# Gather pacing on GpSimd in the expert-choice phase and the order of ScalarE work inside the attention loop

A Trainium2 kernel in raw Bass, reviewed for correctness before it was run.

## The reference

~~~python
import numpy as np
import jax
import jax.numpy as jnp
def _softmax(x, axis=-1):
    return jax.nn.softmax(x, axis=axis)
def _gelu(x):
    return jax.nn.gelu(x, approximate=True)
def _silu(x):
    return jax.nn.silu(x)
def _sigmoid(x):
    return jax.nn.sigmoid(x)
def _layernorm(x, axis=-1, eps=1e-05):
    m = jnp.mean(x, axis=axis, keepdims=True)
    v = jnp.var(x, axis=axis, keepdims=True)
    return (x - m) / jnp.sqrt(v + eps)
def _scatter_add(tgt, idx, src, axis=0):
    return tgt.at[idx].add(src)
def _segment_sum(src, seg, n):
    return jax.ops.segment_sum(src, seg, n)
kernel_name = 'mk_audio_tower_d2_tok_audfeat512_r4_c8bde2'
def setup_inputs(seed: int=0):
    np.random.seed(seed)
    _w = jnp.asarray
    def _rec_inputs():
        import jax
        import jax.numpy as jnp
        _rk = jax.random.key(seed)
        x = 3.78913e-05 + 1.00016 * jax.random.normal(jax.random.fold_in(_rk, 1), (16, 750, 64), jnp.float32)
        return x
    x = _rec_inputs()
    def _L0_tok_setup():
        import jax, jax.numpy as jnp
        import numpy as np
        CONTEXT = 5
        DILATION = 1
        EPS = 1e-05
        key = jax.random.key(seed)
        k1, k2, k3 = jax.random.split(key, 3)
        B, T, D, O = (64, 500, 64, 128)
        x = jax.random.normal(k1, (B, T, D), dtype=jnp.float32)
        K = D * CONTEXT
        W = jax.random.normal(k2, (O, K), dtype=jnp.float32) / np.sqrt(K).astype(np.float32)
        b = jax.random.normal(k3, (O,), dtype=jnp.float32) * 0.01
        gamma = jnp.ones((O,), dtype=jnp.float32)
        beta = jnp.zeros((O,), dtype=jnp.float32)
        return {'x': x, 'W': W, 'b': b, 'gamma': gamma, 'beta': beta}
    _L0_tok_all = _L0_tok_setup()
    _L0_tok_in = {k: v for k, v in _L0_tok_all.items() if k in ('W', 'b', 'gamma', 'beta')}
    del _L0_tok_all
    def _L0_attn_setup():
        import jax, jax.numpy as jnp
        import numpy as np
        N, T, C = (8, 512, 128)
        key = jax.random.key(seed)
        ks = jax.random.split(key, 7)
        s = 1.0 / np.sqrt(C)
        return {'x': jax.random.normal(ks[0], (N, T, C), dtype=jnp.float32), 'Wg': jax.random.uniform(ks[1], (3 * C, C), jnp.float32, -s, s), 'bg': jax.random.uniform(ks[2], (3 * C,), jnp.float32, -s, s), 'Wlr': jax.random.uniform(ks[3], (1, C), jnp.float32, -s, s), 'blr': jax.random.uniform(ks[4], (1,), jnp.float32, -s, s), 'Wo': jax.random.uniform(ks[5], (C, C), jnp.float32, -s, s), 'bo': jax.random.uniform(ks[6], (C,), jnp.float32, -s, s)}
    _L0_attn_all = _L0_attn_setup()
    _L0_attn_in = {k: v for k, v in _L0_attn_all.items() if k in ('Wg', 'bg', 'Wlr', 'blr', 'Wo', 'bo')}
    del _L0_attn_all
    def _L0_ffn_setup():
        import jax, jax.numpy as jnp
        import numpy as np
        B, S, D = (8, 2048, 128)
        E, DFF = (16, 128)
        CAPACITY = 2
        key = jax.random.key(seed)
        ks = jax.random.split(key, 4)
        x = jax.random.normal(ks[0], (B, S, D), dtype=jnp.float32)
        gate_weight = jax.random.normal(ks[1], (D, E), dtype=jnp.float32) * 0.006
        w1 = jax.random.normal(ks[2], (E, D, DFF), dtype=jnp.float32) * 0.02
        b1 = jnp.zeros((E, DFF), dtype=jnp.float32)
        w2 = jax.random.normal(ks[3], (E, DFF, D), dtype=jnp.float32) * 0.02
        b2 = jnp.zeros((E, D), dtype=jnp.float32)
        return {'x': x, 'gate_weight': gate_weight, 'w1': w1, 'b1': b1, 'w2': w2, 'b2': b2}
    _L0_ffn_all = _L0_ffn_setup()
    _L0_ffn_in = {k: v for k, v in _L0_ffn_all.items() if k in ('gate_weight', 'w1', 'b1', 'w2', 'b2')}
    del _L0_ffn_all
    def _L1_attn_setup():
        import jax, jax.numpy as jnp
        import numpy as np
        import math
        EMBED = 128
        HEADS = 2
        HEAD_DIM = EMBED // HEADS
        EPS = 1e-05
        def layer_norm(x, g, b):
            mu = jnp.mean(x, axis=-1, keepdims=True)
            var = jnp.var(x, axis=-1, keepdims=True)
            return (x - mu) * jax.lax.rsqrt(var + EPS) * g + b
        key = jax.random.key(seed)
        ks = jax.random.split(key, 16)
        s = 0.02
        inp = {'text_embeds': jax.random.normal(ks[0], (128, 32, EMBED), jnp.float32), 'video_embeds': jax.random.normal(ks[1], (64, 12, EMBED), jnp.float32), 'ln1_g': jnp.ones((EMBED,), jnp.float32), 'ln1_b': jnp.zeros((EMBED,), jnp.float32), 'Wq': jax.random.normal(ks[2], (EMBED, EMBED), jnp.float32) * s, 'bq': jnp.zeros((EMBED,), jnp.float32), 'Wk': jax.random.normal(ks[3], (EMBED, EMBED), jnp.float32) * s, 'bk': jnp.zeros((EMBED,), jnp.float32), 'Wv': jax.random.normal(ks[4], (EMBED, EMBED), jnp.float32) * s, 'bv': jnp.zeros((EMBED,), jnp.float32), 'Wo': jax.random.normal(ks[5], (EMBED, EMBED), jnp.float32) * s, 'bo': jnp.zeros((EMBED,), jnp.float32), 'Wl': jax.random.normal(ks[6], (EMBED, EMBED), jnp.float32) * s, 'bl': jnp.zeros((EMBED,), jnp.float32), 'ln2_g': jnp.ones((EMBED,), jnp.float32), 'ln2_b': jnp.zeros((EMBED,), jnp.float32), 'ln3_g': jnp.ones((EMBED,), jnp.float32), 'ln3_b': jnp.zeros((EMBED,), jnp.float32)}
        return inp
    _L1_attn_all = _L1_attn_setup()
    _L1_attn_in = {k: v for k, v in _L1_attn_all.items() if k in ('video_embeds', 'ln1_g', 'ln1_b', 'Wq', 'bq', 'Wk', 'bk', 'Wv', 'bv', 'Wo', 'bo', 'Wl', 'bl', 'ln2_g', 'ln2_b', 'ln3_g', 'ln3_b')}
    del _L1_attn_all
    def _L1_ffn_setup():
        import jax, jax.numpy as jnp
        import numpy as np
        B, S, H, E, K = (8, 1024, 128, 8, 2)
        key = jax.random.key(seed)
        ks = jax.random.split(key, 7)
        s_h = 1.0 / np.sqrt(H)
        s_2h = 1.0 / np.sqrt(2 * H)
        return {'x': jax.random.normal(ks[0], (B, S, H), dtype=jnp.float32), 'gate_w': jax.random.uniform(ks[1], (H, E), minval=-s_h, maxval=s_h, dtype=jnp.float32), 'gate_b': jax.random.uniform(ks[2], (E,), minval=-s_h, maxval=s_h, dtype=jnp.float32), 'w1': jax.random.uniform(ks[3], (E, H, 2 * H), minval=-s_h, maxval=s_h, dtype=jnp.float32), 'b1': jax.random.uniform(ks[4], (E, 2 * H), minval=-s_h, maxval=s_h, dtype=jnp.float32), 'w2': jax.random.uniform(ks[5], (E, 2 * H, H), minval=-s_2h, maxval=s_2h, dtype=jnp.float32), 'b2': jax.random.uniform(ks[6], (E, H), minval=-s_2h, maxval=s_2h, dtype=jnp.float32)}
    _L1_ffn_all = _L1_ffn_setup()
    _L1_ffn_in = {k: v for k, v in _L1_ffn_all.items() if k in ('gate_w', 'gate_b', 'w1', 'b1', 'w2', 'b2')}
    del _L1_ffn_all
    return {'x': x, 'L0_tok_W': _L0_tok_in['W'], 'L0_tok_b': _L0_tok_in['b'], 'L0_tok_gamma': _L0_tok_in['gamma'], 'L0_tok_beta': _L0_tok_in['beta'], 'L0_attn_Wg': _L0_attn_in['Wg'], 'L0_attn_bg': _L0_attn_in['bg'], 'L0_attn_Wlr': _L0_attn_in['Wlr'], 'L0_attn_blr': _L0_attn_in['blr'], 'L0_attn_Wo': _L0_attn_in['Wo'], 'L0_attn_bo': _L0_attn_in['bo'], 'L0_ffn_gate_weight': _L0_ffn_in['gate_weight'], 'L0_ffn_w1': _L0_ffn_in['w1'], 'L0_ffn_b1': _L0_ffn_in['b1'], 'L0_ffn_w2': _L0_ffn_in['w2'], 'L0_ffn_b2': _L0_ffn_in['b2'], 'L1_attn_video_embeds': _L1_attn_in['video_embeds'], 'L1_attn_ln1_g': _L1_attn_in['ln1_g'], 'L1_attn_ln1_b': _L1_attn_in['ln1_b'], 'L1_attn_Wq': _L1_attn_in['Wq'], 'L1_attn_bq': _L1_attn_in['bq'], 'L1_attn_Wk': _L1_attn_in['Wk'], 'L1_attn_bk': _L1_attn_in['bk'], 'L1_attn_Wv': _L1_attn_in['Wv'], 'L1_attn_bv': _L1_attn_in['bv'], 'L1_attn_Wo': _L1_attn_in['Wo'], 'L1_attn_bo': _L1_attn_in['bo'], 'L1_attn_Wl': _L1_attn_in['Wl'], 'L1_attn_bl': _L1_attn_in['bl'], 'L1_attn_ln2_g': _L1_attn_in['ln2_g'], 'L1_attn_ln2_b': _L1_attn_in['ln2_b'], 'L1_attn_ln3_g': _L1_attn_in['ln3_g'], 'L1_attn_ln3_b': _L1_attn_in['ln3_b'], 'L1_ffn_gate_w': _L1_ffn_in['gate_w'], 'L1_ffn_gate_b': _L1_ffn_in['gate_b'], 'L1_ffn_w1': _L1_ffn_in['w1'], 'L1_ffn_b1': _L1_ffn_in['b1'], 'L1_ffn_w2': _L1_ffn_in['w2'], 'L1_ffn_b2': _L1_ffn_in['b2']}
def reference(x, L0_tok_W, L0_tok_b, L0_tok_gamma, L0_tok_beta, L0_attn_Wg, L0_attn_bg, L0_attn_Wlr, L0_attn_blr, L0_attn_Wo, L0_attn_bo, L0_ffn_gate_weight, L0_ffn_w1, L0_ffn_b1, L0_ffn_w2, L0_ffn_b2, L1_attn_video_embeds, L1_attn_ln1_g, L1_attn_ln1_b, L1_attn_Wq, L1_attn_bq, L1_attn_Wk, L1_attn_bk, L1_attn_Wv, L1_attn_bv, L1_attn_Wo, L1_attn_bo, L1_attn_Wl, L1_attn_bl, L1_attn_ln2_g, L1_attn_ln2_b, L1_attn_ln3_g, L1_attn_ln3_b, L1_ffn_gate_w, L1_ffn_gate_b, L1_ffn_w1, L1_ffn_b1, L1_ffn_w2, L1_ffn_b2):
    import jax
    import jax.numpy as jnp
    def _L0_tok_ref(x, W, b, gamma, beta):
        import jax, jax.numpy as jnp
        import numpy as np
        CONTEXT = 5
        DILATION = 1
        EPS = 1e-05
        B, T, D = x.shape
        new_T = T - DILATION * (CONTEXT - 1)
        win = jnp.concatenate([x[:, i * DILATION:i * DILATION + new_T, :] for i in range(CONTEXT)], axis=-1)
        y = jnp.einsum('btk,ok->bto', win, W) + b
        y = jax.nn.relu(y)
        mean = jnp.mean(y, axis=(0, 1))
        var = jnp.mean(jnp.square(y - mean), axis=(0, 1))
        y = (y - mean) * jax.lax.rsqrt(var + EPS) * gamma + beta
        return y
    def _L0_attn_ref(x, Wg, bg, Wlr, blr, Wo, bo):
        import jax, jax.numpy as jnp
        import numpy as np
        N, T, C = (8, 512, 128)
        g = x @ Wg.T + bg
        q, k, v = jnp.split(g, 3, axis=-1)
        lr = x @ Wlr.T + blr
        k = k / jnp.linalg.norm(k, axis=-1, keepdims=True)
        def step(S, kv_t):
            k_t, v_t = kv_t
            u_t = v_t - jnp.einsum('nc,ncd->nd', k_t, S)
            S = S + k_t[:, :, None] * u_t[:, None, :]
            return (S, u_t)
        S0 = jnp.zeros((x.shape[0], C, C), dtype=x.dtype)
        _, u = jax.lax.scan(step, S0, (k.transpose(1, 0, 2), v.transpose(1, 0, 2)))
        u = u.transpose(1, 0, 2)
        kv = jnp.einsum('ntk,ntv->nkv', k, lr * u)
        y = jnp.einsum('nsk,nkv->nsv', q, kv)
        return y @ Wo.T + bo
    def _L0_ffn_ref(x, gate_weight, w1, b1, w2, b2):
        import jax, jax.numpy as jnp
        import numpy as np
        B, S, D = (8, 2048, 128)
        E, DFF = (16, 128)
        CAPACITY = 2
        Bx, Sx, Dx = x.shape
        num_experts = gate_weight.shape[1]
        k = Sx // num_experts * CAPACITY
        logits = jnp.einsum('bsd,de->bse', x, gate_weight)
        affinity = jax.nn.softmax(logits, axis=-1).transpose(0, 2, 1)
        gating, index = jax.lax.top_k(affinity, k)
        x_in = jnp.take_along_axis(x[:, None, :, :], index[..., None], axis=2)
        h = jax.nn.gelu(jnp.einsum('bekd,edh->bekh', x_in, w1) + b1[None, :, None, :])
        x_e = jnp.einsum('bekh,ehd->bekd', h, w2) + b2[None, :, None, :]
        weighted = gating[..., None] * x_e
        out = jnp.zeros_like(x)
        idx_flat = index.reshape(Bx, num_experts * k)
        vals_flat = weighted.reshape(Bx, num_experts * k, Dx)
        out = out.at[jnp.arange(Bx)[:, None], idx_flat].add(vals_flat)
        return out
    def _L1_attn_ref(text_embeds, video_embeds, ln1_g, ln1_b, Wq, bq, Wk, bk, Wv, bv, Wo, bo, Wl, bl, ln2_g, ln2_b, ln3_g, ln3_b):
        import jax, jax.numpy as jnp
        import numpy as np
        import math
        EMBED = 128
        HEADS = 2
        HEAD_DIM = EMBED // HEADS
        EPS = 1e-05
        def layer_norm(x, g, b):
            mu = jnp.mean(x, axis=-1, keepdims=True)
            var = jnp.var(x, axis=-1, keepdims=True)
            return (x - mu) * jax.lax.rsqrt(var + EPS) * g + b
        t = layer_norm(text_embeds, ln1_g, ln1_b)
        vd = layer_norm(video_embeds, ln1_g, ln1_b)
        T, Nw, _ = t.shape
        V, Fr, _ = vd.shape
        q = (t @ Wq.T + bq).reshape(T, Nw, HEADS, HEAD_DIM)
        k = (vd @ Wk.T + bk).reshape(V, Fr, HEADS, HEAD_DIM)
        v = (vd @ Wv.T + bv).reshape(V, Fr, HEADS, HEAD_DIM)
        logits = jnp.einsum('avhd,bthd->abhvt', k, q) / math.sqrt(HEAD_DIM)
        weights = jax.nn.softmax(logits, axis=3)
        attn = jnp.einsum('avhd,abhvt->abhtd', v, weights)
        attn = attn.transpose(0, 1, 3, 2, 4).reshape(V, T, Nw, EMBED)
        attn = attn.mean(axis=0)
        o = attn @ Wo.T + bo
        o = layer_norm(o, ln2_g, ln2_b)
        lin = o @ Wl.T + bl
        out = layer_norm(o + lin, ln3_g, ln3_b)
        return out
    def _L1_ffn_ref(x, gate_w, gate_b, w1, b1, w2, b2):
        import jax, jax.numpy as jnp
        import numpy as np
        B, S, H, E, K = (8, 1024, 128, 8, 2)
        logits = jnp.einsum('bsh,he->bse', x, gate_w) + gate_b
        topk_vals, topk_idx = jax.lax.top_k(logits, K)
        topk_weights = jax.nn.softmax(topk_vals, axis=-1)
        mask = jax.nn.one_hot(topk_idx, E, dtype=topk_weights.dtype)
        weights = jnp.einsum('bske,bsk->bse', mask, topk_weights)
        h = jax.nn.relu(jnp.einsum('bsh,ehf->bsef', x, w1) + b1)
        expert_out = jnp.einsum('bsef,efh->bseh', h, w2) + b2
        return jnp.einsum('bseh,bse->bsh', expert_out, weights)
    h = _L0_tok_ref(x, L0_tok_W, L0_tok_b, L0_tok_gamma, L0_tok_beta)
    h = h + _L0_attn_ref(_layernorm(h, axis=-1), L0_attn_Wg, L0_attn_bg, L0_attn_Wlr, L0_attn_blr, L0_attn_Wo, L0_attn_bo)
    h = h + _L0_ffn_ref(_layernorm(h, axis=-1), L0_ffn_gate_weight, L0_ffn_w1, L0_ffn_b1, L0_ffn_w2, L0_ffn_b2)
    h = h + _L1_attn_ref(_layernorm(h, axis=-1), L1_attn_video_embeds, L1_attn_ln1_g, L1_attn_ln1_b, L1_attn_Wq, L1_attn_bq, L1_attn_Wk, L1_attn_bk, L1_attn_Wv, L1_attn_bv, L1_attn_Wo, L1_attn_bo, L1_attn_Wl, L1_attn_bl, L1_attn_ln2_g, L1_attn_ln2_b, L1_attn_ln3_g, L1_attn_ln3_b)
    h = h + _L1_ffn_ref(_layernorm(h, axis=-1), L1_ffn_gate_w, L1_ffn_gate_b, L1_ffn_w1, L1_ffn_b1, L1_ffn_w2, L1_ffn_b2)
    return h
_drawn_inputs = setup_inputs
def setup_inputs(seed=0):
    import zlib
    import numpy as np
    out = dict(_drawn_inputs(seed))
    spreads = {'L0_tok_gamma': (1.0, 0.2),
     'L0_tok_beta': (0.0, 0.1),
     'L0_ffn_b1': (0.0, 0.8),
     'L0_ffn_b2': (0.0, 0.8),
     'L1_attn_ln1_g': (1.0, 0.6),
     'L1_attn_ln1_b': (0.0, 0.402),
     'L1_attn_bq': (0.0, 0.8),
     'L1_attn_bk': (0.0, 0.8),
     'L1_attn_bv': (0.0, 0.1),
     'L1_attn_bo': (0.0, 0.1),
     'L1_attn_bl': (0.0, 0.1),
     'L1_attn_ln2_g': (1.0, 0.2),
     'L1_attn_ln2_b': (0.0, 0.1),
     'L1_attn_ln3_g': (1.0, 0.2),
     'L1_attn_ln3_b': (0.0, 0.1)}
    factors = {'L0_tok_b': 4.088,
     'L0_ffn_gate_weight': 8.0,
     'L0_ffn_w1': 8.0,
     'L0_ffn_w2': 8.0,
     'L1_attn_video_embeds': 7.487,
     'L1_attn_Wq': 8.0,
     'L1_attn_Wk': 8.0,
     'L1_attn_Wv': 2.88,
     'L1_ffn_gate_b': 3.655,
     'L1_ffn_b1': 8.0,
     'L1_ffn_b2': 5.737}
    for name, (base, spread) in spreads.items():
        noise = np.random.default_rng([zlib.crc32(name.encode()), seed]).standard_normal(out[name].shape)
        drawn = base * np.exp(spread * noise) if base else spread * noise
        out[name] = jnp.asarray(drawn.astype(out[name].dtype))
    for name, factor in factors.items():
        out[name] = (out[name] * factor).astype(out[name].dtype)
    return out
~~~

## The kernel before

This version passed the check below.

Parts that the change does not touch are left out, as marked.

~~~python
from contextlib import ExitStack
import numpy as np
import concourse.bass as bass
from concourse import mybir
ALU = mybir.AluOpType
ACT = mybir.ActivationFunctionType
F32 = mybir.dt.float32
BF16 = mybir.dt.bfloat16
AX_X = mybir.AxisListType.X
P = 128
B = 16
T_IN = 750
CTX = 5
T = T_IN - CTX + 1
C = 128
NC = 6
LAST = T - (NC - 1) * P
TP = NC * P
NCH = B * NC
PAIRS = B // 2
HALF_T = T // 2
EVEN = ((0, HALF_T + 1), (HALF_T + 1, HALF_T - 1))
GC = 3
GW = GC * P
HALF = P // 2
LEVELS = (2, 4, 8, 16, 32, 64)
NL = len(LEVELS)
E0 = 16
CAP = T // E0 * 2
E1 = 8
NV = 64
FR = 12
NFREE = (384, T - 384)
EPS = 1e-5
# ... lines 35 to 38 left out
def phase_scope(nc, k):
# ... lines 40 to 42 left out
    def sb(name, shape, dt=F32):
        return stack.enter_context(nc.sbuf_tensor(name, shape, dt))
    def sem(name):
        taken.append(stack.enter_context(nc.semaphore(name)))
# ... lines 47 to 52 left out
def conv_phase(nc, k):
    stack, sb, sem = phase_scope(nc, k)
    with stack:
# ... lines 56 to 58 left out
        RING = 3
# ... lines 60 to 228 left out
def norm_phase(nc, k, tag, twice=False, shift=False):
    stack, sb, sem = phase_scope(nc, k)
    with stack:
        st = k.st
        tmp = sb(tag + "tmp", [P, 4, NCH])
        chain, rooted = k.norm_chain, k.norm_rooted
        chain0, rooted0 = k.norm_past
# ... lines 236 to 321 left out
def delta_phase(nc, k):
    stack, sb, sem = phase_scope(nc, k)
    with stack:
        BS = 16
        BIG = 2 * BS
        NB = P // BS
        HB = NB // 2 * 12
        INV = 2 * (BS - 2) + 1
# ... lines 330 to 338 left out
        NT = sb("NT", [P, 12, P])
        D = sb("D", [P, 12, P])
        DT = sb("DT", [P, 12, P])
        W = sb("W", [P, 12, HALF])
        R = sb("R", [P, 2, P])
# ... lines 344 to 347 left out
        UU = sb("UU", [P, 2, 2 * P])
        S = sb("S", [P, 2, P])
        kvs = sb("kvs", [P, 2, P])
        PT = sb("PT", [P, 2, P + 1])
        M = sb("M", [P, 2, P])
# ... lines 353 to 362 left out
        LV = NL + 1
# ... lines 364 to 373 left out
        UP = 2 * (NC - 1)
# ... lines 375 to 787 left out
class ExpertOrder:
    TILES = 2 * E0 * CAP // P
    BATCHES = 6
    def __init__(self):
        half = (self.TILES + 1) // 2
        self.batch = []
        for g in range(self.BATCHES):
            lows = [t for t in (2 * g, 2 * g + 1) if t < half - 1]
            highs = [t for t in (half - 1 + 2 * g, half + 2 * g) if t < self.TILES]
            self.batch.append((lows, highs))
    def count(self, g):
        return len(self.batch[g][0]) + len(self.batch[g][1])
    def batch_of(self, tile):
# ... lines 801 to 862 left out
def expert_choice_phase(nc, k):
    stack, sb, sem = phase_scope(nc, k)
    with stack:
        F32R = mybir.dt.float32r
        HB = B // 2
        order = ExpertOrder()
        units = order.units()
        TILES = order.TILES
        HT = TILES * PAIRS // 2
        SEL = 5
        rounds = (CAP + 7) // 8
        EW = 2 * CAP
        TW = T + 2
        PIECES = order.pieces()
# ... lines 877 to 879 left out
        z = yT[0][:, NC * B * E0:].rearrange("p (m e) -> p m e", e=E0)
        zs = sb("zs", [P, 3, NCH])
        sel = sb("x_sel", [P, SEL, TW], F32R)
        AF = (yT[1][:, 0:T], sb("x_af", [P, T])[:, :])
        HP = PAIRS // 2
        HCH = NCH // 2
        PICKS = 3 * rounds - 1
        FIRST_PICKS = 15
# ... lines 888 to 906 left out
        row_ps, row_moved, row_ready = sem("row_ps"), sem("row_moved"), sem("row_ready")
        got = [sem(f"got{g}") for g in range(order.BATCHES)]
        t_ps, t_moved, hid_ps, hid_ready, o_ps, o_ready = (
            sem(x) for x in ("g_t_ps", "g_t_moved", "g_hid_ps", "g_hid_ready", "g_o_ps", "g_o_ready"))
# ... lines 911 to 923 left out
        with nc.Block() as block:
# ... lines 925 to 963 left out
                    dve.wait_ge(lg_free, HP * (hf + 1) + 1)
                    nc.vector.tensor_reduce(top, part, AX_X, ALU.max).then_inc(chain, 1)
                    dve.wait_ge(chain, 5 * hf + 1)
                    nc.vector.tensor_tensor(part, part, top[:, :, None].to_broadcast([P, HCH, E0]),
                                            ALU.subtract).then_inc(chain, 1)
                    dve.wait_ge(expd, hf + 1)
                    nc.vector.tensor_reduce(total, part, AX_X, ALU.add).then_inc(chain, 1)
                    dve.wait_ge(chain, 5 * hf + 3)
                    nc.vector.reciprocal(inv, total).then_inc(chain, 1)
                    dve.wait_ge(chain, 5 * hf + 4)
                    nc.vector.tensor_tensor(
                        aff.rearrange("p c (b e) -> p b c e", e=E0)[:, hf * HB:(hf + 1) * HB],
                        part.rearrange("p (b c) e -> p b c e", c=NC),
                        inv.rearrange("p (b c) -> p b c", c=NC)[:, :, :, None].to_broadcast([P, HB, NC, E0]),
                        ALU.mult).then_inc(chain, 1)
                def pick(hf, n):
                    r, step = divmod(n, 3)
                    best = pack[:, hf, 1, r * 8:(r + 1) * 8]
                    if n == 0:
                        dve.wait_ge(af_ready, hf + 1)
                    if hf or n:
                        dve.wait_ge(picked, hf * PICKS + n)
                    if step == 0:
                        nc.vector.max(best, AF[hf]).then_inc(picked, 1)
                    elif step == 1:
                        nc.vector.max_index(places[:, r * 8:(r + 1) * 8], best, AF[hf]).then_inc(picked, 1)
                    else:
                        nc.vector.match_replace(AF[hf], best, AF[hf], -1.0).then_inc(picked, 1)
                    if n == PICKS - 1:
                        dve.wait_ge(picked, (hf + 1) * PICKS)
                        nc.vector.tensor_copy(pack[:, hf, 0, :], places[:, :]).then_inc(packed, 1)
                        dve.wait_ge(packed, hf + 1)
                softmax(0)
                for n in range(PICKS):
                    pick(0, n)
                softmax(1)
                for n in range(FIRST_PICKS):
                    pick(1, n)
                dve.wait_ge(tables, 32)
                dve.wait_ge(row_moved, 1)
                for p, kind, x in units:
                    if kind == "turned":
                        dve.wait_ge(y_high, order.tiles_until(p * order.BATCHES + x + 1))
                        if (p, x) == (HP, 0):
                            dve.wait_ge(row_moved, 2)
                        for tile in turned_tiles(p, x):
                            col = column(p, tile)
                            if col >= 8:
                                dve.wait_ge(spread, order.spreads(col - 7))
                            nc.vector.scalar_tensor_tensor(
                                out=yl[:, col % 8, :], in0=k.ps[:, 1 + x % 2, (tile % 4) * P:(tile % 4 + 1) * P],
                                scalar=gates[:, col:col + 1], in1=yh[:, col % 8, :].bitcast(F32),
                                op0=ALU.mult, op1=ALU.subtract).then_inc(y_low, 1)
                        for tile in turned_tiles(p, x):
                            col = column(p, tile)
                            if col >= SEL:
                                dve.wait_ge(spread, order.spreads(col - SEL + 1))
                            nc.vector.tensor_scalar(sel[:, col % SEL, :], iota[:, :], place[:, col:col + 1], None,
                                                    ALU.is_equal).then_inc(chosen, 1)
                            if col % 2 == 0 and FIRST_PICKS + col // 2 < PICKS:
                                pick(1, FIRST_PICKS + col // 2)
                    elif kind == "added":
                        par, s = x
                        b = 2 * p + par
                        dve.wait_ge(b_ps, 2 * b + s + 1)
                        bank = k.ps[:, 7, 0:GW].rearrange("p (c d) -> p c d", d=C)
                        if s == 0:
                            hh = k.h[:, b, 0:GC, :]
                            nc.vector.tensor_tensor(hh, hh, bank, ALU.add).then_inc(h_added, 1)
                        else:
                            hh = k.h[:, b, GC:NC - 1, :]
                            nc.vector.tensor_tensor(hh, hh, bank[:, 0:GC - 1, :], ALU.add)
                            hh = k.h[0:LAST, b, NC - 1, :]
                            nc.vector.tensor_tensor(hh, hh, bank[0:LAST, GC - 1, :], ALU.add).then_inc(h_added, 1)
                        dve.wait_ge(h_added, 2 * b + s + 1)
                        for c in range(GC * s, GC * s + GC):
                            last = nc.vector.bn_stats(k.st[:, b * NC + c, :], k.h[:, b, c, :])
                        last.then_inc(counted, 1)
                dve.wait_ge(counted, 2 * B)
            @block.gpsimd
            def _(pool):
                def rows_of(hf):
                    pool.wait_ge(row_moved, hf + 1)
                    if hf == 0:
                        pool.wait_ge(tables, 32)
                    nc.gpsimd.tensor_tensor(rowf[:, :], place[:, hf * HT:(hf + 1) * HT],
                                            base[:, hf * HT:(hf + 1) * HT], ALU.add).then_inc(row_ready, 1)
                    pool.wait_ge(row_ready, 2 * hf + 1)
                    nc.gpsimd.tensor_copy(rowu[:, hf * HT:(hf + 1) * HT], rowf[:, :]).then_inc(row_ready, 1)
                    pool.wait_ge(row_ready, 2 * hf + 2)
                for p in range(PAIRS):
                    if p % HP == 0:
                        for g in range(4):
                            pool.wait_ge(kept[g], 16 * (1 + g % 2) * (p + HP))
                        rows_of(p // HP)
                    for g in range(order.BATCHES):
                        if p:
                            pool.wait_ge(t_ps, (p - 1) * order.BATCHES + g + 1)
                        lows, highs = order.batch[g]
                        for j, tile in enumerate(lows + highs):
                            col = column(p, tile)
                            nc.gpsimd.indirect_dma_start(
                                out=xg[:, 4 * g + j, :], out_offset=None, in_=k.xs,
                                in_offset=bass.IndirectOffsetOnAxis(ap=rowu[:, col:col + 1], axis=0),
                            ).then_inc(got[g], 16)
            @block.scalar
            def _(act):
                def normed(i, g):
                    act.wait_ge(nt.turned, (i - 1) * 4 + (g + 1))
                    act.wait_ge(kept[g], i * 16 * (1 + g % 2))
                    for j in range(GC):
                        at = chunk(i, g, j)
                        last = nc.scalar.activation(nt.xl[:, g, j, :], k.h[:, at // NC, at % NC, :], ACT.Identity,
                                                    bias=k.mean[:, at:at + 1], scale=k.rstd[:, at:at + 1])
                    last.then_inc(nt.normed, 1)
                def logits(i):
                    act.wait_ge(lg_ps, i + 1)
                    nc.scalar.activation(z[:, i * 12:(i + 1) * 12, :],
                                         k.ps[:, 4, 0:12 * E0].rearrange("p (m e) -> p m e", e=E0),
                                         ACT.Copy).then_inc(lg_free, 1)
                def exponent(hf):
                    act.wait_ge(chain, 5 * hf + 2)
                    part = z[:, hf * HCH:(hf + 1) * HCH, :]
                    nc.scalar.activation(part, part, ACT.Exp).then_inc(expd, 1)
                def affinities(hf):
                    act.wait_ge(af_ps, hf + 1)
                    nc.scalar.activation(AF[hf], k.psf[:, 5 * 512:5 * 512 + T], ACT.Copy).then_inc(af_ready, 1)
                act.sem_inc(lg_free, 1)
                for i in range(PAIRS):
                    nt.scalar(act, i)
                    ahead = HP <= i + 1 < PAIRS
                    if ahead:
                        normed(i + 1, 0)
                    logits(i)
                    if ahead:
                        normed(i + 1, 1)
                    if i == HP - 1:
                        exponent(0)
                    if ahead:
                        normed(i + 1, 2)
                        normed(i + 1, 3)
                    if i == HP - 1:
                        affinities(0)
                def move_rows(hf):
                    act.wait_ge(row_ps, hf + 1)
                    nc.scalar.activation(gates[:, hf * HT:(hf + 1) * HT], k.ps[:, 7, P:P + HT], ACT.Copy)
                    nc.scalar.activation(place[:, hf * HT:(hf + 1) * HT], k.ps[:, 7, 0:HT],
                                         ACT.Copy).then_inc(row_moved, 1)
                exponent(1)
                move_rows(0)
                affinities(1)
                for p, kind, x in units:
                    if kind == "rows":
                        move_rows(x)
                    elif kind == "gathered":
                        act.wait_ge(t_ps, p * order.BATCHES + x + 1)
                        lows, highs = order.batch[x]
                        nc.scalar.activation(xgT[:, lows[0]:lows[-1] + 1, :],
                                             k.ps[:, 0, 0:len(lows) * P].rearrange("p (t s) -> p t s", s=P), ACT.Copy)
                        nc.scalar.activation(xgT[:, highs[0]:highs[-1] + 1, :],
                                             k.ps[:, 0, len(lows) * P:order.count(x) * P].rearrange(
                                                 "p (t s) -> p t s", s=P), ACT.Copy).then_inc(t_moved, 1)
                    elif kind == "hidden":
                        n = p * E0 + x
                        act.wait_ge(hid_ps, n + 1)
                        if n >= 4:
                            act.wait_ge(o_ps, n - 3)
                        nc.scalar.activation(hid[:, n % 4, :], k.ps[:, 3, 0:EW],
                                             ACT.Gelu_apprx_tanh, bias=k.b1_0[:, x:x + 1]).then_inc(hid_ready, 1)
                    elif kind == "output":
                        n = p * E0 + x
                        act.wait_ge(o_ps, n + 1)
                        if p == 1 and x == 0:
                            act.wait_ge(packed, 1)
                        if p >= 2 and x == 0:
                            act.wait_ge(y_ps, (p - 1) * order.BATCHES)
                        nc.scalar.activation(expert_major(p)[:, :, x * CAP:(x + 1) * CAP],
                                             k.ps[:, 4, 0:EW].rearrange(
                                                 "p (b n) -> p b n", b=2),
                                             ACT.Identity, bias=k.b2_0[:, x:x + 1]).then_inc(o_ready, 1)
                    elif kind == "turned":
                        act.wait_ge(y_ps, p * order.BATCHES + x + 1)
                        for tile in turned_tiles(p, x):
                            col = column(p, tile)
                            if col >= 8:
                                act.wait_ge(spread, order.spreads(col - 7))
                            nc.scalar.activation(yh[:, col % 8, :], k.ps[:, 1 + x % 2, (tile % 4) * P:(tile % 4 + 1) * P],
                                                 ACT.Copy, scale=gates[:, col:col + 1]).then_inc(y_high, 1)
                    elif kind == "spread":
                        tile, par, lo, hi = PIECES[x]
                        b = 2 * p + par
                        if hi + tile * P == (par + 1) * E0 * CAP:
                            act.wait_ge(spread, p * len(PIECES) + x + 1)
                            if b:
                                act.wait_ge(b_ps, 2 * b)
                            nc.scalar.activation(oT[:, :].rearrange("p (s n) -> p s n", s=2), k.ps[:, 5:7, 0:TW // 2],
                                                 ACT.Copy).then_inc(sum_moved, 1)
            @block.tensor
            def _(pe):
                def affinities(hf):
                    pe.wait_ge(chain, 5 * hf + 5)
                    if hf:
                        pe.wait_ge(af_ready, hf)
                    for c in range(NC):
                        n = rows(c)
                        last = nc.tensor.transpose(k.psf[:, 5 * 512 + c * P:5 * 512 + c * P + n],
                                                   aff[0:n, c, hf * P:(hf + 1) * P], k.ident[0:n, 0:n])
                    last.then_inc(af_ps, 1)
                for i in range(PAIRS):
                    if i == HP:
                        affinities(0)
# ... lines 1175 to 1195 left out
                for p, kind, x in units:
                    if kind == "rows":
                        turn_rows(x)
                    elif kind == "gathered":
                        n = p * order.BATCHES + x
                        pe.wait_ge(got[x], 16 * order.count(x) * (p + 1))
                        if n:
                            pe.wait_ge(t_moved, n)
                        for j in range(order.count(x)):
                            last = nc.tensor.transpose(k.ps[:, 0, j * P:(j + 1) * P], xg[:, 4 * x + j, :], k.ident[:, :])
                        last.then_inc(t_ps, 1)
# ... lines 1207 to 1312 left out
                                     bias=k.b1n[:, 0:1]).then_inc(vt_ready, 1)
            @block.tensor
            def _(pe):
                for c in range(NC):
                    pe.wait_ge(normed, c + 1)
                    last = nc.tensor.transpose(k.psf[:, c * P:(c + 1) * P], vx[:, c, :], k.ident[:, :])
                last.then_inc(vt_ps, 1)
                pe.wait_ge(vt_ready, 1)
                for s in range(2):
                    nc.tensor.matmul(k.ps[:, 2 + s, 0:GW], k.wk[:, :], vT[:, s * GW:(s + 1) * GW],
                                     start=True, stop=True).then_inc(k_ps, 1)
                pe.wait_ge(vd_ready, 1)
                for v in range(FR):
                    last = nc.tensor.matmul(k.ps[:, 4 + v // 4, (v % 4) * C:(v % 4 + 1) * C],
                                            vD[:, v].rearrange("p h a -> p (h a)"), k.wv[:, :], start=True, stop=True)
                    if v % 4 == 3:
                        last.then_inc(v_ps, 1)
def attention_phase(nc, k):
    stack, sb, sem = phase_scope(nc, k)
    with stack:
        nt = NormTranspose(nc, k, "a_", sb, sem)
        qT = sb("qT", [P, 2, TP])
        nm = sb("nm", [P, 2, P], BF16)
        eb = sb("eb", [P, 4, FR, P])
        t1 = sb("t1", [P, 2, 6, P])
        t2 = sb("t2", [P, 3, P])
        den = sb("den", [P, 2, P])
        rd = sb("rd", [P, 2, P])
        aT = sb("aT", [P, 2, P])
        bq8 = sb("bq8", [P, 1])
        one = sb("one", [1, P])
        q_ps, q_ready, q_bias, l_ps, m_ready, shifted, e_ready = (
            sem(x) for x in ("q_ps", "q_ready", "q_bias", "l_ps", "nm_ready", "shifted", "e_ready"))
        tree, summed, rd_ready, w_ready, a_ps, a_ready, o_ps, o_ready = (
            sem(x) for x in ("tree", "summed", "rd_ready", "aw_ready", "a_ps", "a_ready", "ao_ps", "ao_ready"))
        logged, folded = sem("logged"), sem("folded")
        ST = 2 * NC
        FB = FR // 3
        slots = {1: 2, 3: 3, NC + 1: 0, NC + 3: 1}
        big = k.big[:].rearrange("p b c d -> p (b c) d")
        def lbanks(n):
            o = 3 * (n % 2) * 512
            return k.psf[:, o:o + FR * P].rearrange("p (v t) -> p v t", t=P)
        def half(x):
            return slice(x * NV, (x + 1) * NV)
        def place(n, hd):
            return half(hd if n // 4 % 2 == 0 else 1 - hd)
        def slot(n):
            i, g = n // ST, slots.get(n % ST)
            if n < 0 or n >= NCH or g is None:
                return None
            i += g < 2
            return (i, g) if i < PAIRS else None
        with nc.Block() as block:
            @block.vector
            def _(dve):
                nc.vector.tensor_scalar(bq8[:], k.bq[:, 0:1], 0.125, None, ALU.mult).then_inc(q_bias, 1)
                nc.vector.memset(one[:], 1.0).then_inc(q_bias, 1)
                for n in range(NCH + 2):
                    w = n - 2
                    if 0 <= w < NCH:
                        dve.wait_ge(tree, w + 1)
                        nc.vector.tensor_tensor(t2[:], t1[:, w % 2, 0:3], t1[:, w % 2, 3:6], ALU.add).then_inc(folded, 1)
                        dve.wait_ge(folded, w + 1)
                        if w >= 2:
                            dve.wait_ge(logged, w - 1)
                        nc.vector.tensor_reduce(den[:, w % 2, :], t2[:].rearrange("p v t -> p t v"), AX_X,
                                                ALU.add).then_inc(summed, 1)
                    if n < NCH:
                        dve.wait_ge(l_ps, n + 1)
                        nc.vector.tensor_reduce(nm[:, n % 2, :], lbanks(n).rearrange("p v t -> p t v"), AX_X,
                                                ALU.max, negate=True).then_inc(m_ready, 1)
                    if 0 <= w < NCH:
                        dve.wait_ge(rd_ready, w + 1)
                        nc.vector.tensor_tensor(eb[:, w % 4], eb[:, w % 4],
                                                rd[:, w % 2, None, :].to_broadcast([P, FR, P]),
                                                ALU.mult).then_inc(w_ready, 1)
                dve.wait_ge(o_ready, NCH)
            @block.scalar
            def _(act):
                def norm(i, g):
                    for j in range(GC):
                        c = (g % 2) * GC + j
                        at = i * ST + (g // 2) * NC + c
                        last = nc.scalar.activation(nt.xl[:, g, j, :], k.h[:, i * 2 + g // 2, c, :], ACT.Identity,
                                                    scale=k.rstd[:, at:at + 1], bias=k.mean[:, at:at + 1])
                    last.then_inc(nt.normed, 1)
                def query(i, g, bank):
                    act.wait_ge(q_ps, i * 4 + g + 1)
                    nc.scalar.activation(qT[:, g // 2, (g % 2) * GW:(g % 2 + 1) * GW], k.ps[:, bank, 0:GW],
                                         ACT.Identity, scale=0.125, bias=bq8[:, 0:1]).then_inc(q_ready, 1)
                nc.scalar.preload_act_table_set("natural_log_exp_and_others")
                for g in range(2):
                    norm(0, g)
                for g in range(2):
                    nt.move(act, 0, g, 6 + g, k.g1[:, 0:1], k.b1n[:, 0:1])
                act.wait_ge(q_bias, 2)
                for g in range(2):
                    query(0, g, 4 + g)
                for n in range(NCH + 6):
                    o = n - 6
                    if o >= 0:
                        act.wait_ge(o_ps, o + 1)
                        nc.scalar.activation(big[:, o, :], k.ps[:, 7, 0:P], ACT.Copy).then_inc(o_ready, 1)
                    a = n - 4
                    if 0 <= a < NCH:
                        act.wait_ge(a_ps, a + 1)
                        nc.scalar.activation(aT[:, a % 2, :], k.ps[:, 6, 0:P], ACT.Copy).then_inc(a_ready, 1)
                    if slot(n):
                        nt.move(act, *slot(n), 7, k.g1[:, 0:1], k.b1n[:, 0:1])
                    if slot(n - 1):
                        query(*slot(n - 1), 7)
                    e = n - 1
                    if 0 <= e < NCH:
                        for s in range(3):
                            act.wait_ge(shifted, 3 * e + s + 1)
                            nc.scalar.activation(eb[:, e % 4, s * FB:(s + 1) * FB], lbanks(e)[:, s * FB:(s + 1) * FB],
                                                 ACT.Exp).then_inc(e_ready, 1)
                    w = n - 2
                    if 0 <= w < NCH:
                        act.wait_ge(summed, w + 1)
                        if w >= 2:
                            act.wait_ge(w_ready, w - 1)
                        nc.scalar.activation(rd[:, w % 2, :], den[:, w % 2, :], ACT.Ln).then_inc(logged, 1)
                        act.wait_ge(logged, w + 1)
                        nc.scalar.activation(rd[:, w % 2, :], rd[:, w % 2, :], ACT.Exp, scale=-1.0).then_inc(rd_ready, 1)
                    if slot(n + 1):
                        norm(*slot(n + 1))
            @block.gpsimd
            def _(pool):
                for n in range(NCH):
                    e = eb[:, n % 4]
                    pool.wait_ge(e_ready, 3 * n + 3)
                    if n >= 2:
                        pool.wait_ge(folded, n - 1)
                    nc.gpsimd.tensor_tensor(t1[:, n % 2], e[:, 0:6], e[:, 6:12], ALU.add).then_inc(tree, 1)
            @block.tensor
            def _(pe):
                def query(i, g, bank):
                    pe.wait_ge(nt.moved, i * 4 + g + 1)
                    nc.tensor.matmul(k.ps[:, bank, 0:GW], k.wq[:, :], nt.xT[:, g // 2, (g % 2) * GW:(g % 2 + 1) * GW],
                                     start=True, stop=True).then_inc(q_ps, 1)
                def shift(e):
                    pe.wait_ge(m_ready, e + 1)
                    for s in range(3):
                        nc.tensor.matmul(lbanks(e)[:, s * FB:(s + 1) * FB, :], k.identb[:, :],
                                         nm[:, e % 2, None, :].to_broadcast([P, FB, P]), start=False, stop=True,
                                         skip_group_check=True).then_inc(shifted, 1)
                for g in range(2):
                    nt.turn(pe, 0, g, 6 + g)
                for g in range(2):
                    query(0, g, 4 + g)
                pe.wait_ge(q_bias, 2)
                for n in range(NCH + 5):
                    a = n - 4
                    logits, values = n < NCH, 0 <= a < NCH
                    if logits and n % NC == 0:
                        pe.wait_ge(q_ready, n // NC * 2 + 2)
                    if values:
                        pe.wait_ge(w_ready, a + 1)
                        if a:
                            pe.wait_ge(a_ready, a)
                    for v in range(FR):
                        if v == 2 * FB and 1 <= n <= NCH:
                            shift(n - 1)
                        if logits:
                            if v % FB == 0 and n >= 2:
                                pe.wait_ge(e_ready, 3 * (n - 2) + v // FB + 1)
                            for hd in range(2):
                                last = nc.tensor.matmul(
                                    lbanks(n)[place(n, hd), v, :], k.Kt[half(hd), v, :],
                                    qT[half(hd), n // NC % 2, (n % NC) * P:(n % NC + 1) * P],
                                    start=(v % FB == 0), stop=True, skip_group_check=True)
                            if v == FR - 1:
                                last.then_inc(l_ps, 1)
                        if values:
                            for hd in range(2):
                                last = nc.tensor.matmul(
                                    k.ps[half(hd), 6, 0:P], k.Vd[place(a, hd), v, half(hd)],
                                    eb[place(a, hd), a % 4, v, :], start=(v == 0), stop=(v == FR - 1))
                            if v == FR - 1:
                                last.then_inc(a_ps, 1)
                    now, before, o = slot(n), slot(n - 1), n - 5
                    if now or before:
                        if o >= 1:
                            pe.wait_ge(o_ready, o)
                        if before:
                            query(*before, 7)
                        if now:
                            if o < 1 and n > 1:
                                pe.wait_ge(q_ready, now[0] * 4 + now[1])
                            nt.turn(pe, *now, 7)
                    if 0 <= o < NCH:
                        pe.wait_ge(a_ready, o + 1)
                        if now:
                            pe.wait_ge(nt.moved, now[0] * 4 + now[1] + 1)
                        elif before:
                            pe.wait_ge(q_ready, before[0] * 4 + before[1] + 1)
                        elif o:
                            pe.wait_ge(o_ready, o)
                        nc.tensor.matmul(k.ps[:, 7, 0:P], one[0:1, :], k.bo1[0:1, :], start=True, stop=False)
                        nc.tensor.matmul(k.ps[:, 7, 0:P], aT[:, o % 2, :], k.wo1[:, :],
                                         start=False, stop=True).then_inc(o_ps, 1)
class TailOrder:
    PROLOGUE = [("turn_o", 0, 0), ("turn_o", 1, 0), ("lin", 0, 0), ("lin", 1, 0), ("turn_x", 0, 0), ("turn_x", 1, 0),
                ("logits", 0, 0)]
    BY_VECTOR = ("lin", "logits", "bias")
    def __init__(self):
        self.steady, self.ending = self.pair(False), self.pair(True)
        assert len(self.steady) % 4 == 0
    def pair(self, last_pair):
        out = []
        for u in range(2 * E1):
            par, e = divmod(u, E1)
            front = not (last_pair and par)
            out += [("hidden", x, u) for x in range(4)]
            if e == 0 and front:
                out += [("turn_o", g, u) for g in range(2)]
            if e == 1 and front:
                out += [("lin", g, u) for g in range(2)]
            if e == 2:
                out.append(("wT", 0, u))
            if e == 3:
# ... lines 1536 to 1557 left out
def tail_phase(nc, k):
    stack, sb, sem = phase_scope(nc, k)
    with stack:
        F32R = mybir.dt.float32r
        order = TailOrder()
        PRO = len(order.PROLOGUE)
# ... lines 1564 to 1586 left out
        U = 2 * E1
        SMALL, RANKS, RANKED = 10, 18, 12
        ROOT = (2, 3, 1)
# ... lines 1590 to 1613 left out
        with nc.Block() as block:
# ... lines 1615 to 1814 left out
            def _(act):
# ... lines 1816 to 1825 left out
                def body(i, last_pair):
                    for n, (kind, x, u) in enumerate(order.of(last_pair)):
# ... lines 1828 to 1839 left out
                        if x == 3 and e == 0:
                            act.wait_ge(ranked, nth(i, par, RANKS, RANKED))
                            nc.scalar.activation(mx[:, 0, :], pm[:], ACT.Exp).then_inc(expd, 1)
                nc.scalar.preload_act_table_set("exp_and_others")
                for n, (kind, x, _) in enumerate(order.PROLOGUE):
# ... lines 1845 to 1928 left out
def audio_tower(nc, a, out):
    k = Ctx()
    with ExitStack() as ctx:
        def sb(name, shape, dt=F32):
            return ctx.enter_context(nc.sbuf_tensor(name, shape, dt))
        k.out = out
        k.xT = a["xT"]
        k.ps = ctx.enter_context(nc.psum_tensor("banks", [P, 8, 512], F32))[:]
        k.psf = k.ps.rearrange("p b n -> p (b n)")
        k.h = sb("h", [P, B, NC, C])
        k.mean = sb("mean", [P, NCH])
        k.rstd = sb("rstd", [P, NCH])
        k.st = sb("st", [P, NCH, 6])
        k.eps = sb("eps", [P, 1])
        k.w_in = ctx.enter_context(nc.semaphore("w_in"))
        k.rest_in = ctx.enter_context(nc.semaphore("rest_in"))
        k.stored = ctx.enter_context(nc.semaphore("stored"))
        k.norm_chain, k.norm_rooted = (
            ctx.enter_context(nc.semaphore(x)) for x in ("norm_chain", "norm_rooted"))
# ... lines 1948 to 2017 left out
        k.xs = nc.dram_tensor("xs", (B * T, C), F32, kind="Internal").ap()
        k.blocks = nc.dram_tensor("blocks", (2, 4, 12, 32, 32), F32, kind="Internal").ap()
        k.lists = nc.dram_tensor("lists", (2, 2, E0 * (B // 2) * CAP), F32, kind="Internal").ap()
# ... lines 2021 to 2026 left out
        with ExitStack() as att:
            k.big = att.enter_context(nc.sbuf_tensor("o_all", [P, B, NC, C], F32))
# ... lines 2029 to 2049 left out
def kernel(**inputs):
# ... lines 2051 to 2079 left out
    aps = {n: nc.dram_tensor(f"in_{n}", v.shape, mybir.dt.from_np(v.dtype), kind="ExternalInput").ap()
           for n, v in lay.items()}
    out = nc.dram_tensor("out", (B, T, C), F32, kind="ExternalOutput").ap()
# ... lines 2083 to 2086 left out
~~~

## The change

In the expert-choice phase, GpSimd now waits for each batch of gathers to land before it issues the next batch, so fewer indirect DMAs are in flight. In the attention phase, ScalarE runs the three exponentials of chunk `n - 1` before the attention copy, transpose move and query evacuation of the same trip. The weights in `eb` then reach GpSimd and VectorE sooner, and the logit banks return to TensorE sooner. The arithmetic is unchanged.

~~~diff
--- before.py
+++ after.py
@@ -1065,8 +1065,9 @@
                             nc.gpsimd.indirect_dma_start(
                                 out=xg[:, 4 * g + j, :], out_offset=None, in_=k.xs,
                                 in_offset=bass.IndirectOffsetOnAxis(ap=rowu[:, col:col + 1], axis=0),
                             ).then_inc(got[g], 16)
+                        pool.wait_ge(got[g], 16 * order.count(g) * (p + 1))
             @block.scalar
             def _(act):
                 def normed(i, g):
                     act.wait_ge(nt.turned, (i - 1) * 4 + (g + 1))
@@ -1414,21 +1415,21 @@
                     if o >= 0:
                         act.wait_ge(o_ps, o + 1)
                         nc.scalar.activation(big[:, o, :], k.ps[:, 7, 0:P], ACT.Copy).then_inc(o_ready, 1)
                     a = n - 4
+                    e = n - 1
+                    if 0 <= e < NCH:
+                        for s in range(3):
+                            act.wait_ge(shifted, 3 * e + s + 1)
+                            nc.scalar.activation(eb[:, e % 4, s * FB:(s + 1) * FB], lbanks(e)[:, s * FB:(s + 1) * FB],
+                                                 ACT.Exp).then_inc(e_ready, 1)
                     if 0 <= a < NCH:
                         act.wait_ge(a_ps, a + 1)
                         nc.scalar.activation(aT[:, a % 2, :], k.ps[:, 6, 0:P], ACT.Copy).then_inc(a_ready, 1)
                     if slot(n):
                         nt.move(act, *slot(n), 7, k.g1[:, 0:1], k.b1n[:, 0:1])
                     if slot(n - 1):
                         query(*slot(n - 1), 7)
-                    e = n - 1
-                    if 0 <= e < NCH:
-                        for s in range(3):
-                            act.wait_ge(shifted, 3 * e + s + 1)
-                            nc.scalar.activation(eb[:, e % 4, s * FB:(s + 1) * FB], lbanks(e)[:, s * FB:(s + 1) * FB],
-                                                 ACT.Exp).then_inc(e_ready, 1)
                     w = n - 2
                     if 0 <= w < NCH:
                         act.wait_ge(summed, w + 1)
                         if w >= 2:
~~~

## The check

The check is the build for the chip, then a run in the instruction-level simulator with its race detector on. The run must end, and the outputs must be finite and agree with the reference within bounds. The ways it can end:

A. it passes
B. a data race: two accesses to the same memory (SBUF, PSUM or DRAM) that nothing orders, a PSUM bank conflict among them
C. a semaphore race: a wait that different increments can meet, or an increment or clear that is not ordered with a wait and can change what the wait sees
D. deadlock or hang: instructions wait on each other for ever, whether the build finds the cycle, the simulator stops, or the run times out
E. NaN or inf turns up in an output or on the way
F. wrong values: finite, but they differ from the reference by more than the check allows
G. a read of memory that was never written or still holds another tile's data, or an access out of bounds
H. the build refuses the kernel: no space, an operand or instruction that the hardware rules do not allow, or a check of the builder such as low-precision accumulation
I. the chip stops the program with an error

## The review, before the run

**Gather wait.** `TILES` is 2·16·92/128 = 23, so the batch counts are 4, 4, 4, 4, 4, 3.
- After pair `p`, `got[g]` has received exactly `16 * order.count(g) * (p + 1)`.
- Increments for pair `p + 1` cannot arrive early. GpSimd first waits on `t_ps`, which TensorE raises only after its own wait on the same `got` value.
- The DMAs need no engine to finish, so the wait closes no cycle. It also retires reads of `rowu` earlier. Safe.

**Progress of the attention loop.** On trip `n`, ScalarE now needs `shifted` up to 3n before anything but the `big` copy.
- TensorE issues `shift(n - 1)` at `v == 8` of its own trip `n`.
- Up to there it needs `e_ready` for `n - 2`, `a_ready >= n - 4`, `w_ready >= n - 3` and `m_ready >= n`, and where `n % NC == 0` also `q_ready >= n // NC * 2 + 2`. All come from ScalarE trips up to `n - 1` or VectorE trips up to `n - 1`.
- The tail of TensorE trip `n - 1` may wait on `moved` or `q_ready` from ScalarE trip `n - 1`. The exponent now ahead of those needs only `v == 8` of that same TensorE trip. No deadlock.

**`eb[:, e % 4]`.** `exp(e)` overwrites chunk `e - 4`. The `a_ps` wait for `a = e - 4` is in the previous ScalarE trip, and `shifted` also follows those matmuls in TensorE order. Safe.

**`aT`.** The slot is rewritten after `act.wait_ge(o_ps, o + 1)` at the top of the trip. Safe.

**Bank 6.** `pe.wait_ge(a_ready, a)` is explicit, and for `a == 0` the prologue query waits on `moved`. Safe.

**`lbanks`.** Each third is one bank, and `e_ready` is still raised by the read itself. Safe.

**`qT`, `nt.xT`.** Rewrites follow `q_ps` or `turned`, which come after TensorE's earlier reads. Safe.

**Bank 7.** This place deserves the least trust. Transposes, queries and output projections share it, so the moved evacuations matter.
- Steady trips are guarded explicitly by `o_ready`, `moved` or `q_ready` before the projection.
- The first projection is not. `slot(3)` is `(0, 3)`, so on trip 4 TensorE runs `query(*before, 7)` into bank 7. ScalarE reads columns 0:384 in `query(*slot(n - 1), 7)`, raising `q_ready` to 4.
- On trip 5, `o = 0`, and both `now` and `before` are None. `elif o:` is false for zero, so only `pe.wait_ge(a_ready, o + 1)`, that is 1, precedes the two matmuls that write `k.ps[:, 7, 0:P]`.

Could another wait on TensorE trip 5 cover the query read?
- `e_ready >= 12` at `v == 8` means `exp(3)`, on ScalarE trip 4. Before the change `exp(3)` followed the query, so this wait ordered the read. Now `exp(3)` comes first and proves nothing about it.
- `a_ready >= 1` is the `a = 0` copy, still ahead of the query on trip 4.
- `w_ready >= 2` leads back to `rd_ready >= 2`, ScalarE trip 3.
- `m_ready >= 5` leads through VectorE trip 4 to `tree >= 3`, `e_ready` 9 and `rd_ready >= 2`, all ScalarE trip 3.
- `q_ready >= 4` is awaited only at `n = 6`, one trip too late.

So TensorE's `start=True` write and ScalarE's read of the same bank and partitions have no happens-before path. The Trainium skill's page "PSUM — Partial Sum Buffer" says that two engines on one bank and quadrant collide, and that the hardware does not arbitrate. The query would usually finish first, because TensorE waits for a long VectorE reduction, so values would probably be right. A detector that follows semaphore order should still report the pair.

**Numerics, shapes, table set.** Nothing changes.

Chances: A 10%, B 82%, C 2%, D 2%, E 0.5%, F 1.5%, G 0.5%, H 1%, I 0.5%.

Forecast: B.

## The result

The version failed with a data race.

~~~text
PsumBankConflict: PSUM bank conflict (core 0): PE WRITE(banks) and the earlier Activation READ(banks) both use PSUM bank 7, partitions 0-31, and nothing orders them: the earlier instruction is Activation instruction #1160 and engine PE is only synchronized with Activation instructions through #1159. Two engines may not access one 2048-byte PSUM bank within the same 32-partition quadrant at the same time, reads included and whether or not their bytes overlap (here partitions 0-127 on Activation and 0-127 on PE): the bank is one single-ported RAM per partition and the hardware does not arbitrate. On trn2 the NEFF runs to completion and NRT reports TRAINIUM_NC_ERROR_TYPE_PSUM_COLLISION (NRT_EXEC_COMPLETED_WITH_ERR, code 1004), a colliding read can return corrupted data and a colliding Activation or DVE write is mostly dropped; measured for every pairing of a PE write, an Activation read or write and a DVE read or write in one block, clean across quadrants and across banks. Order the two with a semaphore wait, or put them on different banks. (neuron-cc's scheduler fences such pairs, in a pass concourse does not run; Tile serializes the accesses to each PSUM bank.)
Prior Instruction I-13701 : ACT Activation wait:S[q_ps]>=4 out=[dt.float32@qT_set+1152:[[1536, 128], [1, 384]]] in=[dt.float32@banks_set+3584:[[4096, 128], [1, 384]], dt.float32@bq8_set:[[1, 128], [1, 1]], 0.125, 0] func=ActivationFunctionType.Identity  update:S[q_ready]++1
Current Instruction I-15847 :  PE Matmult wait:S[a_ready]>=1 out=[dt.float32@banks_set+3584:[[4096, 128], [1, 128]]] in=[dt.float32@bo1_set:[[128, 1], [1, 128]], dt.float32@one_set:[[128, 1], [1, 128]]] start_tensor_calc=True stop_tensor_calc=False tile_size=(32, 128) tile_position=(0, 0) 
~~~

## The repair

A later version passed the same check. Against the failing version:

~~~diff
--- before.py
+++ after.py
@@ -1505,18 +1505,20 @@
                             nt.turn(pe, *now, 7)
                     if 0 <= o < NCH:
                         pe.wait_ge(a_ready, o + 1)
                         if now:
                             pe.wait_ge(nt.moved, now[0] * 4 + now[1] + 1)
                         elif before:
                             pe.wait_ge(q_ready, before[0] * 4 + before[1] + 1)
                         elif o:
                             pe.wait_ge(o_ready, o)
+                        else:
+                            pe.wait_ge(q_ready, 4)
                         nc.tensor.matmul(k.ps[:, 7, 0:P], one[0:1, :], k.bo1[0:1, :], start=True, stop=False)
                         nc.tensor.matmul(k.ps[:, 7, 0:P], aT[:, o % 2, :], k.wo1[:, :],
                                          start=False, stop=True).then_inc(o_ps, 1)
 class TailOrder:
     PROLOGUE = [("turn_o", 0, 0), ("turn_o", 1, 0), ("lin", 0, 0), ("lin", 1, 0), ("turn_x", 0, 0), ("turn_x", 1, 0),
                 ("logits", 0, 0)]
     BY_VECTOR = ("lin", "logits", "bias")
     def __init__(self):
         self.steady, self.ending = self.pair(False), self.pair(True)
~~~

## Why

**The fault.** The change moves the exponentials of chunk `n - 1` ahead of the attention copy, the transpose move and the query evacuation in each ScalarE trip of the attention loop. One bank 7 ordering depended on the old order without any line saying so.

**The two accesses.** With `slots = {1: 2, 3: 3, NC + 1: 0, NC + 3: 1}`, `slot(3)` is `(0, 3)` and `slot(4)` is None.

- On trip 4, TensorE runs `query(*before, 7)` into bank 7. It writes no projection there, because `o = n - 5` is -1.
- ScalarE evacuates that query on its own trip 4, through `query(*slot(n - 1), 7)`. The read covers columns 0:384 of bank 7, and the increment brings `q_ready` to 4.
- On trip 5, `o` is 0, and `now` and `before` are both None. `elif o:` is false for zero, so TensorE waits only on `pe.wait_ge(a_ready, o + 1)`, that is 1, before writing `k.ps[:, 7, 0:P]` with `start=True`.

The printed instructions match. The read waits on `q_ps` >= 4, starts at 3584 (7 × 512, bank 7) and writes `qT` at 1152 (768 + 384, query group 3). The matmul waits on `a_ready` >= 1 and takes `one` and `bo1`.

**What held it together before.** At `v == 8` of trip 5, TensorE waits for `e_ready` >= 3·3 + 2 + 1 = 12, the last third of `exp(3)`, which ScalarE runs on trip 4. In the old order the query stood before `exp(3)` on that engine, so this wait also covered the bank 7 read.

After the change, ScalarE trip 4 reads: three exponentials, the `aT` copy for `a = 0`, then the query. Both `e_ready` >= 12 and `a_ready` >= 1 now end before the query. The waits on `w_ready` and `m_ready` lead back to ScalarE work no later than trip 3. The tool's numbers agree: TensorE is synchronized through Activation #1159, and the query is #1160. The `a = 0` copy stands directly before the query in the code.

**Why only here.** Other projections are fenced by `nt.moved`, `q_ready` or `o_ready` in the same chain of branches. The query into bank 7 on trip 2 is fenced by the `q_ready` wait before the turn on trip 3. Later queries share their trip with a projection that waits for their `q_ready` value. The query of trip 4 has no projection after it in its own trip, and the first projection falls into the empty branch.

**The repair.** `else:` with `pe.wait_ge(q_ready, 4)` fills that branch. It runs once, at `o == 0`. `q_ready` is then at most 4: two prologue queries, then those of trips 2 and 4. The next query comes from `slot(7)`, on trip 8. Reaching 4 therefore means the conflicting read has completed.

It is a cure and not a silencing, because it creates the missing order between the two instructions. It adds no cycle: all that ScalarE's trip 4 query needs from TensorE is issued by TensorE trip 4. The repaired version passed.

**Unrelated lines.** The repair leaves both the new GpSimd wait on `got[g]` and the new ScalarE order in place, and the version with them passes. The GpSimd wait plays no part. The reordering is legal once the wait is explicit.

**Not settled.** No run shows whether the read and the write would overlap in time, or whether any value would come out wrong.

## On a chip

Yes, if the two accesses meet: the Trainium skill's page "PSUM — Partial Sum Buffer" says that a TensorE write and a ScalarE read on one bank and quadrant raise `PSUM_COLLISION` (the run completes with status 1004) and that the colliding read mostly gets wrong data, which here would land in `qT`. By the code, TensorE must first wait for a VectorE reduction of chunk 4, so the read may usually finish in time; nothing shown measures that, and nothing in the kernel guarantees it.

## The review in hindsight

The forecast was right, down to the bank, the two instructions and the trips. The deciding step was asking which waits on TensorE trip 5 could still cover the query read, and seeing that `e_ready >= 12` did so only while `exp(3)` came after the query: "Now `exp(3)` comes first and proves nothing about it." Working the branch chain out at `o = 0`, where `elif o:` is false, showed that no direct wait stood in for it.

Tracing `a_ready`, `w_ready`, `m_ready` and the late `q_ready` wait to their ScalarE trips then closed every remaining path. The tool's boundary between #1159 and #1160 agrees with that trace. No real flaw shows in the argument.

## What to carry to other kernels

When instructions are reordered on one engine, list every semaphore that the moved instruction raises and find what other engines learn from it by implication: the instructions it was moved ahead of are no longer covered by its semaphore. Check each reuse of a shared PSUM bank for a wait that covers the read: on the read itself, or on a later compute instruction of the same engine that still follows it after the reorder. Work the first trips through by hand, since branches such as `elif o:` drop the wait at zero.
